# A change to a kernel

A Trainium2 kernel in Tile for eight cores. Each change is traced through the code before it is run; then its result is given, and at the end why.

## The kernel

This version passes the check below. Lines that stand in the diff are not repeated here, as marked.

~~~python
import math
import numpy as np
import ml_dtypes
import concourse.bass as bass
import concourse.tile as tile
from concourse import mybir
F = mybir.ActivationFunctionType
A = mybir.AluOpType
AX = mybir.AxisListType
BF = mybir.dt.bfloat16
F32 = mybir.dt.float32
F32R = mybir.dt.float32r
DEPTH = 6
GROUP = [list(range(8))]
SH = ("core_a", "core_b", "hbm")
def input_shard_spec():
    return {
        "L0_attn_x": (SH, None, None),
        "L1_attn_A_log": (SH, None),
        "L1_attn_B": (SH, None),
        "L1_attn_C": (SH, None),
        "L1_attn_Dp": (SH,),
        "L1_attn_dt": (SH,),
    }
def _spike_thresholds():
    def count(y):
        m, c = 0.0, 0
        for _ in range(5):
            m = 0.9 * m + y - (1.0 if m > 1.0 else 0.0)
            c += m > 1.0
        return c
    th = []
    for k in range(1, 6):
        lo, hi = 0.0, 4.0
        for _ in range(80):
            mid = 0.5 * (lo + hi)
            lo, hi = (lo, mid) if count(mid) >= k else (mid, hi)
        th.append(hi)
    return th
def _consts():
    bf = ml_dtypes.bfloat16
# ... lines 42 to 48 stand in the diff
    th = 2 * np.pi * (f + 0.25) / 512
    ang = l[:, :, None] * th[None, None, :]
    fwd = np.stack([np.cos(ang), np.sin(ang)], axis=1).reshape(128, 2 * 4 * 512).astype(bf)
    fp = (np.arange(4)[None, :] * 128 + p[:, None])
    lc = 4 * (np.arange(512) % 128) + np.arange(512) // 128
    ang2 = (2 * np.pi * (fp + 0.25) / 512)[:, :, None] * lc[None, None, :]
    inv = (np.stack([np.cos(ang2), np.sin(ang2)], axis=1) / 512).reshape(128, 2 * 4 * 512).astype(bf)
    return small, fwd, inv
def kernel(tc, ins, outs):
    nc = tc.nc
    small_np, fwd_np, inv_np = _consts()
    small_d = nc.inline_tensor(small_np, name="c_small")
# ... lines 61 to 67 stand in the diff
        tc.psum_pool(name="ps", bufs=1) as ps,
        nc.allow_low_precision(reason="bf16 branches"),
        nc.allow_non_contiguous_dma("weights"),
    ):
        V, S, G, T = nc.vector, nc.scalar, nc.gpsimd, nc.tensor
        def mm(out, lhsT, rhs, start=True, stop=True, **k):
            return T.matmul(out, lhsT, rhs, start=start, stop=stop, skip_group_check=True, **k)
        def bank(name, dt=F32, w=512):
# ... lines 76 to 235 stand in the diff
            for b in range(4):
# ... lines 237 to 334 stand in the diff
                T.transpose(p[:, k * 128:k * 128 + 128], src(k), I)
            o = cst.tile([128, n * 128], dt, name=name)
            V.tensor_copy(o[:], p[:, 0:n * 128])
            return o
        fcT = transposed(lambda k: fcw[:, k, :], 4, "fcT", F32R)
        pjT = transposed(lambda k: pjw[:, k * 128:k * 128 + 128], 4, "pjT", F32R)
        s4 = transposed(lambda k: sq5[:, (0, 2, 3, 4)[k], :], 4, "s4")
# ... lines 342 to 358 stand in the diff
        a1 = cst.tile([8, 2, 64], F32, name="a1")
        S.activation(a1[:], ssm[:, 0], F.Exp, scale=-1.0)
        dtb = dtt[:].unsqueeze(2).to_broadcast([8, 2, 64])
        ld = cst.tile([8, 2, 2, 64], F32, name="ld")
        V.tensor_tensor(ld[:, 0], a1[:], dtb, op=A.mult)
# ... lines 364 to 369 stand in the diff
        lt = cst.tile([128, 16], F32, name="lt")
        V.tensor_copy(lt[:], lt_p[:, 0:16])
# ... lines 372 to 380 stand in the diff
        for q in range(4):
            S.activation(eq4[:, q, :], lt[:, 0:8], F.Exp, scale=-float(q))
        for hh in range(2):
            sl = slice(64 * hh, 64 * hh + 64)
            for q in range(4):
                V.tensor_tensor(wq4[sl, :, hh, q], eq4[sl, q, :], lt[sl, 8:16], op=A.mult)
        kk_p = bgbank("kk_p")
        for dd in range(8):
            mm(kk_p[:, dd * 8:dd * 8 + 8], pwe[:, dd, :], wq4[:, dd].rearrange("p a b -> p (a b)"))
        kk = cst.tile([128, 4, 16], BF, name="kk")
        V.tensor_copy(kk[:].rearrange("p q (h d) -> p d h q", h=2), kk_p[:, 0:64].rearrange("p (d h q) -> p d h q", h=2, q=4))
        kf_p = bgbank("kf_p")
        for cs in range(2):
            for fb in range(4):
                sl = slice((cs * 4 + fb) * 16, (cs * 4 + fb) * 16 + 16)
                for q in range(4):
                    mm(kf_p[:, sl], fwd[:, cs, q, fb * 128:fb * 128 + 128], kk[:, q, :], start=q == 0, stop=q == 3 and cs == 1)
                if cs == 0:
                    mm(kf_p[:, sl], o1[0:1, :], dpr[:], start=False)
        kmine = cst.tile([128, 128], BF, name="kmine")
        V.tensor_copy(kmine[:], kf_p[:, 0:128])
        kall = cst.tile([128, 8, 128], BF, name="kall")
        with tc.collective(replica_groups=GROUP, shared_outs=[kall[:]], sems=1) as cc:
            (rk_,) = cc.sems
# ... lines 405 to 536 stand in the diff
~~~

## The check

Each version is built for the chip and then run in the instruction-level simulator with its race detector on. The run must end, and the outputs must be finite and agree with the reference within bounds. A version can fail by a data race, a semaphore race, a deadlock, NaN or inf, wrong values, a read of memory that it has not written, or a refusal by the build. The simulator fills memory that was never written with NaN and refuses most reads of bytes that still belong to an earlier tile. Tile gives a tile its slot at its first write; tiles of one tag take their slots in the order in which the code first writes them, while other ready work may be reordered; a deadlock over slots is found when the kernel is built.

## Change 1, to the kernel above

~~~diff
--- before.py
+++ after.py
@@ -42,7 +42,7 @@
     eye = np.eye(128, dtype=np.float32)
     cen = eye - 1.0 / 128
     blk = np.kron(np.eye(8), np.ones((16, 16))).astype(np.float32)
-    small = np.concatenate([eye, cen, blk, np.kron(np.eye(8), np.ones((16, 1)))], axis=1).astype(bf)
+    small = np.concatenate([eye, cen, blk, 0.5 * cen, np.kron(np.eye(8), np.ones((16, 1)))], axis=1).astype(bf)
     p = np.arange(128)
     f = np.arange(512)
     l = 4 * p[:, None] + np.arange(4)[None, :]
@@ -61,7 +61,7 @@
     fwd_d = nc.inline_tensor(fwd_np, name="c_fwd")
     inv_d = nc.inline_tensor(inv_np, name="c_inv")
     TH = _spike_thresholds()
-    HALVES = [(0, 256), (256, 256)]
+    H2 = range(2)
     with (
         tc.sbuf_pool(name="cst", bufs=1) as cst,
         tc.sbuf_pool(name="wrk", bufs=2) as wrk,
@@ -76,160 +76,187 @@
             return ps.tile([128, w], dt, name=name, tag="w", bufs=5)
         def bgbank(name, dt=F32, w=512):
             return ps.tile([128, w], dt, name=name, tag="bg", bufs=1)
+        def flat(ap):
+            return ap.rearrange("p a b -> p (a b)")
         S.preload_act_table_set("natural_log_exp_and_others")
+        def D(out, in_):
+            nc.sync.dma_start(out=out, in_=in_)
         x0 = cst.tile([128, 4, 128], BF, name="x0")
-        nc.sync.dma_start(out=x0[:], in_=ins["L0_attn_x"][0].rearrange("(p t) c -> p t c", t=4))
-        small = cst.tile([128, 392], BF, name="small")
-        nc.scalar.dma_start(out=small[:], in_=small_d[:, :])
-        I, C, BLK = small[:, 0:128], small[:, 128:256], small[:, 256:384]
-        rows = cst.tile([34, 128], BF, name="rows")
-        for k, n in enumerate(("ln1_w", "ln1_b", "bo", "ln2_w", "ln2_b")):
-            nc.sync.dma_start(out=rows[6 * k:6 * k + 6, :], in_=ins["L0_attn_" + n][:, :])
-        wqkv, wo2, w1 = [], [], []
-        for i in range(DEPTH):
-            a = cst.tile([128, 3, 128], BF, name=f"wqkv{i}")
-            b = cst.tile([128, 5, 128], BF, name=f"wo2_{i}")
-            c = cst.tile([128, 512], BF, name=f"w1_{i}")
-            wqkv.append(a), wo2.append(b), w1.append(c)
-        for i in range(DEPTH):
-            for j, n in enumerate(("wq", "wk", "wv")):
-                (nc.scalar if i == 0 else nc.sync).dma_start(out=wqkv[i][:, j, :], in_=ins["L0_attn_" + n][i])
-            nc.sync.dma_start(out=wo2[i][:, 0, :], in_=ins["L0_attn_wo"][i])
-            nc.sync.dma_start(out=w1[i][:], in_=ins["L0_attn_w1"][i])
-            nc.sync.dma_start(out=wo2[i][:, 1:5, :], in_=ins["L0_attn_w2"][i].rearrange("(b f) c -> f b c", b=4))
-        for k, n in enumerate(("L1_attn_bout", "L1_ffn_mu_r", "L1_ffn_mu_k")):
-            nc.gpsimd.dma_start(out=rows[30 + k:31 + k, :], in_=ins[n][:].unsqueeze(0))
-        nc.gpsimd.dma_start(out=rows[33:34, :], in_=ins["L1_attn_bin_"][:].unsqueeze(0))
+        D(x0[:], ins["L0_attn_x"][0].rearrange("(p t) c -> p t c", t=4))
+        small = cst.tile([128, 520], BF, name="small")
+        D(small[:], small_d[:, :])
+        I, C, BLK, CH, HB = small[:, 0:128], small[:, 128:256], small[:, 256:384], small[:, 384:512], small[:, 512:520]
+        rowsA = cst.tile([12, 128], BF, name="rowsA")
+        rowsB = cst.tile([22, 128], BF, name="rowsB")
+        wqkv = cst.tile([128, 6, 3, 128], BF, name="wqkv")
+        wo2 = cst.tile([128, 6, 5, 128], BF, name="wo2")
+        w1 = cst.tile([128, 6, 512], BF, name="w1")
+        L = lambda n: ins["L0_attn_" + n]
+        D(rowsA[0:6, :], L("ln1_w")[:, :])
+        for j, n in enumerate(("wq", "wk", "wv")):
+            D(wqkv[:, 0, j, :], L(n)[0])
+        D(rowsA[6:12, :], L("ln1_b")[:, :])
+        D(rowsB[0:6, :], L("ln2_w")[:, :])
+        D(rowsB[6:12, :], L("ln2_b")[:, :])
+        D(rowsB[12:18, :], L("bo")[:, :])
+        D(wo2[:, 0, 0, :], L("wo")[0])
+        D(w1[:, 0, :], L("w1")[0])
+        D(wo2[:, 0, 1:5, :], L("w2")[0].rearrange("(b f) c -> f b c", b=4))
+        for k, n in enumerate(("L1_attn_bout", "L1_ffn_mu_r", "L1_ffn_mu_k", "L1_attn_bin_")):
+            D(rowsB[18 + k:19 + k, :], ins[n][:].unsqueeze(0))
+        for j, n in enumerate(("wq", "wk", "wv")):
+            D(wqkv[:, 1:6, j, :], L(n)[1:6].rearrange("i p c -> p i c"))
+        D(wo2[:, 1:6, 0, :], L("wo")[1:6].rearrange("i p c -> p i c"))
+        D(w1[:, 1:6, :], L("w1")[1:6].rearrange("i p c -> p i c"))
+        for i in range(1, DEPTH):
+            D(wo2[:, i, 1:5, :], L("w2")[i].rearrange("(b f) c -> f b c", b=4))
         binr = cst.tile([1, 128], BF, name="binr")
-        nc.gpsimd.dma_start(out=binr[:], in_=ins["L1_attn_bin_"][:].unsqueeze(0))
+        D(binr[:], ins["L1_attn_bin_"][:].unsqueeze(0))
         dpr = cst.tile([1, 16], BF, name="dpr")
-        nc.gpsimd.dma_start(out=dpr[:], in_=ins["L1_attn_Dp"][:].unsqueeze(0))
+        D(dpr[:], ins["L1_attn_Dp"][:].unsqueeze(0))
         ssm = cst.tile([8, 3, 2, 64], BF, name="ssm")
         for k, n in enumerate(("A_log", "B", "C")):
-            nc.gpsimd.dma_start(out=ssm[:, k], in_=ins["L1_attn_" + n].rearrange("(h d) n -> d h n", h=2))
+            D(ssm[:, k], ins["L1_attn_" + n].rearrange("(h d) n -> d h n", h=2))
         dtt = cst.tile([8, 2], BF, name="dtt")
-        nc.gpsimd.dma_start(out=dtt[:], in_=ins["L1_attn_dt"][:].rearrange("(h d) -> d h", h=2))
+        D(dtt[:], ins["L1_attn_dt"][:].rearrange("(h d) -> d h", h=2))
         fcw = cst.tile([128, 4, 128], BF, name="fcw")
-        nc.gpsimd.dma_start(out=fcw[:], in_=ins["L0_ffn_W_fc"].rearrange("(b f) c -> f b c", b=4))
+        D(fcw[:], ins["L0_ffn_W_fc"].rearrange("(b f) c -> f b c", b=4))
         pjw = cst.tile([128, 512], BF, name="pjw")
-        nc.gpsimd.dma_start(out=pjw[:], in_=ins["L0_ffn_W_proj"][:, :])
+        D(pjw[:], ins["L0_ffn_W_proj"][:, :])
         sq5 = cst.tile([128, 5, 128], BF, name="sq5")
         for k, n in enumerate(("L1_attn_Win", "L1_attn_Wout", "L1_ffn_W_r", "L1_ffn_W_k", "L1_ffn_W_v")):
-            nc.gpsimd.dma_start(out=sq5[:, k], in_=ins[n][:, :])
+            D(sq5[:, k], ins[n][:, :])
         fwd = cst.tile([128, 2, 4, 512], BF, name="fwd")
-        nc.gpsimd.dma_start(out=fwd[:].rearrange("p a b c -> p (a b c)"), in_=fwd_d[:, :])
+        D(fwd[:].rearrange("p a b c -> p (a b c)"), fwd_d[:, :])
         inv = cst.tile([128, 2, 4, 512], BF, name="inv")
-        nc.gpsimd.dma_start(out=inv[:].rearrange("p a b c -> p (a b c)"), in_=inv_d[:, :])
-        eps = cst.tile([128, 1], F32, name="eps")
-        V.memset(eps[:], 1e-5)
-        eps25 = cst.tile([128, 1], F32, name="eps25")
-        V.memset(eps25[:], 25e-5)
-        oc = cst.tile([128, 1], BF, name="oc")
-        V.memset(oc[:], 1.0 / 128)
-        o1 = cst.tile([128, 128], BF, name="o1")
-        V.memset(o1[:], 1.0)
-        orow = cst.tile([1, 512], BF, name="orow")
-        V.memset(orow[:], 1.0)
-        HB = small[:, 384:392]
+        D(inv[:].rearrange("p a b c -> p (a b c)"), inv_d[:, :])
+        def const(name, v, dt=F32, w=1):
+            t = cst.tile([128, w], dt, name=name)
+            V.memset(t[:], v)
+            return t
+        eps = const("eps", 1e-5)
+        eps25 = const("eps25", 25e-5)
+        eps4 = const("eps4", 4e-5)
+        oc = const("oc", 1.0 / 128, BF)
+        o1 = const("o1", 1.0, BF, 128)
+        nth = cst.tile([128, 5], F32, name="nth")
+        for k in range(5):
+            V.memset(nth[:, k:k + 1], -float(TH[k]))
+        bs = cst.tile([128, 4, 6], F32, name="bs")
+        mv = cst.tile([128, 4, 2], F32, name="mv")
+        lv0 = cst.tile([128, 4], F32, name="lv0")
+        rs0 = cst.tile([128, 4], F32, name="rs0")
+        h0 = cst.tile([128, 4, 128], F32R, name="h0")
+        for h in H2:
+            sl = slice(2 * h, 2 * h + 2)
+            for t in (2 * h, 2 * h + 1):
+                V.bn_stats(bs[:, t, :], x0[:, t, :])
+            for t in (2 * h, 2 * h + 1):
+                V.bn_aggr(mv[:, t, :], bs[:, t, :])
+            S.activation(lv0[:, sl], mv[:, sl, 1], F.Ln, bias=eps[:, 0:1])
+            S.activation(rs0[:, sl], lv0[:, sl], F.Exp, scale=-0.5)
         Ir = cst.tile([128, 128], F32R, name="Ir")
         V.tensor_copy(Ir[:], I)
-        If = cst.tile([128, 128], F32, name="If")
-        G.tensor_copy(If[:], I)
-        vt_p = bank("vt_p", BF, 1024)
-        T.transpose(vt_p[:, 0:34], rows[:], I[0:34, 0:34])
-        vec = cst.tile([128, 34], F32, name="vec")
-        V.tensor_copy(vec[:], vt_p[:, 0:34])
-        vecb = cst.tile([128, 34], BF, name="vecb")
-        V.tensor_copy(vecb[:], vt_p[:, 0:34])
-        xt_p = bank("xt_p", BF, 1024)
         for t in range(4):
-            T.transpose(xt_p[:, t * 128:t * 128 + 128], x0[:, t, :], I)
-        x0T = cst.tile([128, 512], BF, name="x0T")
-        V.tensor_copy(x0T[:], xt_p[:, 0:512])
-        def lns(srcs, w=256, out_dt=BF, fine=False, e=eps, outs_=None):
-            nt = w // 128
-            n = len(srcs)
-            cp, sq, r, lv, rs, out = [], [], [], [], [], []
-            for h, src in enumerate(srcs):
-                c = wrk.tile([128, w], F32 if fine else BF, name="cp", tag=f"cp{h}{fine}")
-                V.tensor_copy(c[:], src)
-                cp.append(c)
-            for h in range(n):
-                q = wrk.tile([128, w], BF, name="sq", tag=f"sq{h}")
-                V.tensor_tensor(q[:], cp[h][:], cp[h][:], op=A.mult)
-                sq.append(q)
-            for h in range(n):
-                k = bank("lnr")
-                for t in range(nt):
-                    mm(k[:, w + t:w + t + 1], sq[h][:, t * 128:t * 128 + 128], oc[:])
-                r.append(k)
-            for h in range(n):
-                v = wrk.tile([128, nt], F32, name="lv", tag=f"lv{h}")
-                S.activation(v[:], r[h][:, w:w + nt], F.Ln, bias=e[:, 0:1])
-                lv.append(v)
-            for h in range(n):
-                v = wrk.tile([128, nt], F32R if fine else BF, name="rs", tag=f"rs{h}{fine}")
-                S.activation(v[:], lv[h][:], F.Exp, scale=-0.5)
-                rs.append(v)
-            for h in range(n):
-                for t in range(nt):
-                    mm(r[h][:, t * 128:t * 128 + 128], rs[h][:, t:t + 1].to_broadcast([128, 128]), Ir[:] if fine else I)
-            for h in range(n):
-                o = outs_[h] if outs_ else wrk.tile([128, w], out_dt, name="xn", tag=f"xn{h}{out_dt}")[:]
-                if len(o.shape) == 3:
-                    V.tensor_tensor(o, cp[h][:].rearrange("p (a b) -> p a b", a=nt), r[h][:, 0:w].rearrange("p (a b) -> p a b", a=nt), op=A.mult)
+            V.tensor_scalar(h0[:, t, :], x0[:, t, :], mv[:, t, 0:1], rs0[:, t:t + 1], op0=A.subtract, op1=A.mult)
+        Z = []
+        for h in H2:
+            z = ps.tile([128, 512], F32, name=f"Z{h}", tag="Z", bufs=2)
+            for t in range(2):
+                mm(z[:, t * 128:t * 128 + 128], h0[:, 2 * h + t, :], Ir[:], start=t == 0)
+            Z.append(z)
+        ZA = [z[:, 0:256] for z in Z]
+        def columns(rows, n, name):
+            p = bgbank(name + "_p", BF, 1024)
+            T.transpose(p[:, 0:n], rows[:], I[0:n, 0:n])
+            v = cst.tile([128, n], F32, name=name)
+            V.tensor_copy(v[:], p[:, 0:n])
+            b = cst.tile([128, n], BF, name=name + "b")
+            V.tensor_copy(b[:], p[:, 0:n])
+            return v, b
+        vA, vAb = columns(rowsA, 12, "vA")
+        def ln(h, src, cb=None, out=None, fine=False, e=eps):
+            cp = wrk.tile([128, 256], F32 if fine else BF, name="cp", tag=f"cp{h}{fine}")
+            sq = wrk.tile([128, 256], BF, name="sq", tag=f"sq{h}")
+            def copy():
+                if cb is None:
+                    V.tensor_copy(cp[:], src)
                 else:
-                    V.tensor_tensor(o, cp[h][:], r[h][:, 0:w], op=A.mult)
-                out.append(o)
+                    V.tensor_scalar(cp[:], src, cb, None, op0=A.add)
+            if h == 0:
+                S.activation(sq[:], src, F.Square, bias=0.0 if cb is None else cb)
+                copy()
+            else:
+                copy()
+                V.tensor_tensor(sq[:], cp[:], cp[:], op=A.mult)
+            r = bank("lnr")
+            for t in range(2):
+                mm(r[:, 256 + t:257 + t], sq[:, t * 128:t * 128 + 128], oc[:])
+            lv = wrk.tile([128, 2], F32, name="lv", tag=f"lv{h}")
+            S.activation(lv[:], r[:, 256:258], F.Ln, bias=e[:, 0:1])
+            rs = wrk.tile([128, 2], F32R if fine else BF, name="rs", tag=f"rs{h}{fine}")
+            S.activation(rs[:], lv[:], F.Exp, scale=-0.5)
+            for t in range(2):
+                mm(r[:, t * 128:t * 128 + 128], rs[:, t:t + 1].to_broadcast([128, 128]), Ir[:] if fine else I)
+            if out is None:
+                out = wrk.tile([128, 256], F32R if fine else BF, name="xn", tag=f"xn{h}{fine}")[:]
+            a, b = cp[:], r[:, 0:256]
+            if len(out.shape) == 3:
+                a, b = (v.rearrange("p (a b) -> p a b", a=2) for v in (a, b))
+            V.tensor_tensor(out, a, b, op=A.mult)
             return out
         def prep_a(i):
-            l1w, l1b = vec[:, i:i + 1], vecb[:, 6 + i:7 + i]
+            wf = cst.tile([128, 3, 128], BF, name=f"wf{i}")
             E = V if i == 0 else G
-            wf = cst.tile([128, 3, 128], BF, name=f"wf{i}")
-            E.tensor_scalar(wf[:].rearrange("p a b -> p (a b)"), wqkv[i][:].rearrange("p a b -> p (a b)"), l1w, 1.0, op0=A.mult, op1=A.mult)
-            return dict(wf=wf)
-        def prep_b(i, d):
-            l1b, bo = vecb[:, 6 + i:7 + i], vecb[:, 12 + i:13 + i]
-            l2w, l2b = vec[:, 18 + i:19 + i], vecb[:, 24 + i:25 + i]
+            E.tensor_scalar(flat(wf[:]), flat(wqkv[:, i]), vA[:, i:i + 1], 1.0, op0=A.mult, op1=A.mult)
+            pb = bgbank("pq")
+            mm(pb[:, 0:1], wqkv[:, i, 0, :], vAb[:, 6 + i:7 + i])
+            mm(pb[:, 1:2], wqkv[:, i, 2, :], vAb[:, 6 + i:7 + i])
+            bq = cst.tile([128, 2], F32, name=f"bq{i}")
+            V.tensor_copy(bq[:], pb[:, 0:2])
+            return dict(wf=wf, bq=bq)
+        def prep_b(i, d, cb):
             E = V if i == 0 else G
+            l2w, l2b, bo = vB[:, i:i + 1], vBb[:, 6 + i:7 + i], vBb[:, 12 + i:13 + i]
             woc = cst.tile([128, 5, 128], BF, name=f"woc{i}")
             smm = wrk.tile([128, 5], F32, name="smm")
             if i == 0:
                 sm = wrk.tile([128, 5], F32, name="sm")
-                V.tensor_reduce(sm[:], wo2[i][:], axis=AX.X, op=A.add)
+                V.tensor_reduce(sm[:], wo2[:, i], axis=AX.X, op=A.add)
                 V.tensor_scalar(smm[:], sm[:], 1.0 / 128, None, op0=A.mult)
+                V.tensor_tensor(woc[:], wo2[:, i], smm[:].unsqueeze(2).to_broadcast([128, 5, 128]), op=A.subtract)
             else:
                 tr = wrk.tile([128, 5, 128], F32, name="tr")
-                src, k, at = wo2[i][:], 64, 0
+                src, k, at = wo2[:, i], 64, 0
                 while k >= 1:
                     dst = tr[:, :, at:at + k]
                     G.tensor_tensor(dst, src[:, :, 0:k], src[:, :, k:2 * k], op=A.add)
                     src, at, k = dst, at + k, k // 2
                 G.tensor_scalar(smm[:].unsqueeze(2), src, 1.0 / 128, 1.0, op0=A.mult, op1=A.mult)
-            E.tensor_tensor(woc[:], wo2[i][:], smm[:].unsqueeze(2).to_broadcast([128, 5, 128]), op=A.subtract)
+                G.tensor_tensor(woc[:], wo2[:, i], smm[:].unsqueeze(2).to_broadcast([128, 5, 128]), op=A.subtract)
             w1f = cst.tile([128, 512], BF, name=f"w1f{i}")
-            E.tensor_scalar(w1f[:], w1[i][:], l2w, 0.99, op0=A.mult, op1=A.mult)
+            E.tensor_scalar(w1f[:], w1[:, i], l2w, 0.99, op0=A.mult, op1=A.mult)
             pb = bgbank("pb")
-            mm(pb[:, 0:1], wqkv[i][:, 0, :], l1b)
-            mm(pb[:, 1:2], wqkv[i][:, 2, :], l1b)
             for b in range(4):
-                mm(pb[:, 2 + b:3 + b], w1[i][:, b * 128:b * 128 + 128], l2b)
-            bc = cst.tile([128, 6], F32, name=f"bc{i}")
-            V.tensor_copy(bc[:, 0:2], pb[:, 0:2])
-            V.tensor_scalar(bc[:, 2:6], pb[:, 2:6], 0.99, None, op0=A.mult)
+                mm(pb[:, b:b + 1], w1[:, i, b * 128:b * 128 + 128], l2b)
+            b1 = cst.tile([128, 4], F32, name=f"b1{i}")
+            V.tensor_scalar(b1[:], pb[:, 0:4], 0.99, None, op0=A.mult)
             bb = wrk.tile([128, 5], BF, name="bb")
-            V.tensor_copy(bb[:], pb[:, 1:6])
-            mm(pb[:, 128:256], bb[:, 0:1].to_broadcast([128, 128]), woc[:, 0, :], stop=False)
-            mm(pb[:, 128:256], bo.to_broadcast([128, 128]), C, start=False)
+            V.tensor_copy(bb[:, 0:4], pb[:, 0:4])
+            V.tensor_copy(bb[:, 4:5], d["bq"][:, 1:2])
+            mm(pb[:, 8:9], woc[:, 0, :], bb[:, 4:5], stop=False)
+            mm(pb[:, 8:9], C, bo, start=False)
             for b in range(4):
-                mm(pb[0:1, 256:384], bb[:, 1 + b:2 + b], woc[:, 1 + b, :], start=b == 0, stop=b == 3)
-            brow = cst.tile([128, 128], BF, name=f"brow{i}")
-            V.tensor_scalar(brow[:], pb[:, 128:256], 0.125, None, op0=A.mult)
-            frow = cst.tile([1, 128], BF, name=f"frow{i}")
-            V.tensor_scalar(frow[:], pb[0:1, 256:384], 0.01, None, op0=A.mult)
+                mm(pb[:, 9:10], woc[:, 1 + b, :], bb[:, b:b + 1], start=b == 0, stop=b == 3)
+            cbs = cst.tile([128, 2], F32, name=f"cbs{i}")
+            if cb is None:
+                V.tensor_copy(cbs[:, 0:1], pb[:, 8:9])
+            else:
+                V.tensor_tensor(cbs[:, 0:1], pb[:, 8:9], cb, op=A.add)
+            V.scalar_tensor_tensor(cbs[:, 1:2], pb[:, 9:10], 0.01, cbs[:, 0:1], op0=A.mult, op1=A.add)
             pt = bgbank("pt", BF, 1024)
             for b in range(4):
-                T.transpose(pt[:, b * 128:b * 128 + 128], w1[i][:, b * 128:b * 128 + 128], I)
+                T.transpose(pt[:, b * 128:b * 128 + 128], w1[:, i, b * 128:b * 128 + 128], I)
             w1t = wrk.tile([128, 512], BF, name="w1t")
             S.activation(w1t[:], pt[:, 0:512], F.Copy)
             pl = bgbank("pl")
@@ -237,98 +264,83 @@
                 mm(pl[:, 0:128], w1t[:, b * 128:b * 128 + 128], woc[:, 1 + b, :], start=b == 0, stop=b == 3)
             lin = cst.tile([128, 128], BF, name=f"lin{i}")
             V.tensor_scalar(lin[:], pl[:, 0:128], l2w, 0.01, op0=A.mult, op1=A.mult)
-            d.update(w1f=w1f, woc=woc, bc=bc, brow=brow, frow=frow, lin=lin)
-        H2 = range(2)
+            d.update(w1f=w1f, woc=woc, b1=b1, lin=lin, ca=cbs[:, 0:1], cf=cbs[:, 1:2])
         P = [prep_a(0)]
-        xcs = []
-        for o, w in HALVES:
-            xc = bank("xc")
-            mm(xc[:, 0:w], C, x0T[:, o:o + w])
-            xcs.append(xc[:, 0:w])
-        z0 = lns(xcs, out_dt=F32R, fine=True)
-        Z = []
-        for h in H2:
-            z = ps.tile([128, 512], F32, name=f"Z{h}", tag="Z", bufs=2)
-            mm(z[:, 0:256], Ir[:], z0[h])
-            Z.append(z)
-        ZA = [z[:, 0:256] for z in Z]
-        prep_b(0, P[0])
-        P.append(prep_a(1))
+        vs = [cst.tile([128, 2, 128], BF, name=f"vs{h}") for h in H2]
+        vB = vBb = None
         for i in range(DEPTH):
             d = P[i]
-            wf, bc = d["wf"], d["bc"]
-            xn = lns(ZA)
-            kp, vp = bank("kp"), bank("vp")
-            qp = []
+            wf = d["wf"]
+            cb = P[i - 1]["cf"] if i else None
+            kq, vp, ek, eq = [], [], [], []
+            for h in H2:
+                x = ln(h, ZA[h], cb)
+                q, v = bank("kq"), bank("vp")
+                kq.append(q), vp.append(v)
+                e1 = wrk.tile([128, 256], BF, name="eq", tag=f"eq{h}")
+                e2 = wrk.tile([128, 256], BF, name="ek", tag=f"ek{h}")
+                eq.append(e1), ek.append(e2)
+                def qside():
+                    mm(q[:, 256:512], wf[:, 0, :], x, start=h == 0)
+                    return lambda: S.activation(e1[:], q[:, 256:512], F.Exp, bias=d["bq"][:, 0:1])
+                def kside():
+                    for t in range(2):
+                        mm(q[:, t * 128:t * 128 + 128], x[:, t * 128:t * 128 + 128], wf[:, 1, :], start=h == 1 and t == 0)
+                    return lambda: S.activation(e2[:], q[:, 0:256], F.Exp)
+                order = (qside, kside) if h == 0 else (kside, qside)
+                acts = [f() for f in order]
+                for a in acts:
+                    a()
+                for t in range(2):
+                    mm(v[:, t * 128:t * 128 + 128], x[:, t * 128:t * 128 + 128], wf[:, 2, :], start=t == 0)
+                V.tensor_copy(flat(vs[h][:]), v[:, 0:256])
+            if i == 0:
+                vB, vBb = columns(rowsB, 22, "vB")
+                prep_b(0, d, None)
+            cx = bank("cx")
             for h in H2:
                 for t in range(2):
-                    c = h * 256 + t * 128
-                    mm(kp[:, c:c + 128], xn[h][:, t * 128:t * 128 + 128], wf[:, 1, :])
-                for t in range(2):
-                    c = h * 256 + t * 128
-                    mm(vp[:, c:c + 128], xn[h][:, t * 128:t * 128 + 128], wf[:, 2, :])
-                q = bank("qp")
-                mm(q[:, 0:256], wf[:, 0, :], xn[h])
-                qp.append(q)
-            ek = wrk.tile([128, 512], BF, name="ek")
-            vs = wrk.tile([128, 512], BF, name="vs")
-            eq = []
-            for h in H2:
-                S.activation(ek[:, h * 256:h * 256 + 256], kp[:, h * 256:h * 256 + 256], F.Exp)
-                V.tensor_copy(vs[:, h * 256:h * 256 + 256], vp[:, h * 256:h * 256 + 256])
-                e_ = wrk.tile([128, 256], BF, name="eq", tag=f"eq{h}")
-                S.activation(e_[:], qp[h][:, 0:256], F.Exp, bias=bc[:, 0:1])
-                eq.append(e_)
-            cx = bank("cx")
-            for t in range(4):
-                mm(cx[:, 0:128], vs[:, t * 128:t * 128 + 128], ek[:, t * 128:t * 128 + 128], start=t == 0, stop=t == 3)
-            for t in range(4):
-                mm(cx[:, 128:129], ek[:, t * 128:t * 128 + 128], o1[:, 0:1], start=t == 0, stop=t == 3)
+                    mm(cx[:, 0:128], vs[h][:, t, :], ek[h][:, t * 128:t * 128 + 128], start=h == 0 and t == 0)
             for h in H2:
                 for t in range(2):
-                    mm(qp[h][:, 256 + 8 * t:264 + 8 * t], eq[h][:, t * 128:t * 128 + 128], HB)
-            rse, qn = [], []
-            for h in H2:
-                r_ = wrk.tile([128, 16], F32, name="rq", tag=f"rq{h}")
-                V.reciprocal(r_[:], qp[h][:, 256:272])
-                x_ = wrk.tile([128, 16, 16], BF, name="rse", tag=f"rse{h}")
-                G.tensor_copy(x_[:], r_[:].unsqueeze(2).to_broadcast([128, 16, 16]))
-                rse.append(x_)
+                    mm(cx[:, 128:129], ek[h][:, t * 128:t * 128 + 128], o1[:, 0:1], start=False)
             cm = wrk.tile([128, 128], BF, name="cm")
             V.tensor_tensor(cm[:], cx[:, 0:128], BLK, op=A.mult)
             rk = wrk.tile([128, 1], F32, name="rk")
             V.reciprocal(rk[:], cx[:, 128:129])
-            mm(cx[:, 256:384], cm[:], d["woc"][:, 0, :])
+            mm(cx[:, 256:384], cm[:], d["woc"][:, 0, :], start=False)
+            M = wrk.tile([128, 128], BF, name="M")
+            V.tensor_scalar(M[:], cx[:, 256:384], rk[:, 0:1], 1.0, op0=A.mult, op1=A.mult)
             for h in H2:
                 for t in range(2):
-                    mm(qp[h][:, t * 128:t * 128 + 128], rse[h][:, 8 * t:8 * t + 8, :].rearrange("p a b -> p (a b)"), I)
-            M = wrk.tile([128, 128], BF, name="M")
-            V.scalar_tensor_tensor(M[:], cx[:, 256:384], rk[:, 0:1], d["brow"][:], op0=A.mult, op1=A.add)
+                    mm(vp[h][:, 256 + 8 * t:264 + 8 * t], eq[h][:, t * 128:t * 128 + 128], HB, start=t == 0)
+                r_ = wrk.tile([128, 16], F32, name="rq", tag=f"rq{h}")
+                V.reciprocal(r_[:], vp[h][:, 256:272])
+                x_ = wrk.tile([128, 16, 16], BF, name="rse", tag=f"rse{h}")
+                V.tensor_copy(x_[:], r_[:].unsqueeze(2).to_broadcast([128, 16, 16]))
+                for t in range(2):
+                    mm(vp[h][:, t * 128:t * 128 + 128], flat(x_[:, 8 * t:8 * t + 8, :]), I, start=False)
+                n_ = wrk.tile([128, 256], BF, name="qn", tag=f"qn{h}")
+                V.tensor_tensor(n_[:], eq[h][:], vp[h][:, 0:256], op=A.mult)
+                mm(ZA[h], M[:], n_[:], start=False)
             for h in H2:
-                n_ = wrk.tile([128, 256], BF, name="qn", tag=f"qn{h}")
-                V.tensor_tensor(n_[:], eq[h][:], qp[h][:, 0:256], op=A.mult)
-                mm(ZA[h], M[:], n_[:], start=False)
-            x2 = lns(ZA)
-            for h in H2:
-                mm(ZA[h], d["lin"][:], x2[h], start=False)
-                mm(ZA[h], d["frow"][:], orow[0:1, 0:256], start=False)
-            for b in range(4):
+                x = ln(h, ZA[h], d["ca"])
                 hss = []
-                for h in H2:
+                for b in range(4):
                     hp = bank("hp")
-                    mm(hp[:, 0:256], d["w1f"][:, b * 128:b * 128 + 128], x2[h])
+                    mm(hp[:, 0:256], d["w1f"][:, b * 128:b * 128 + 128], x)
                     hs = wrk.tile([128, 256], BF, name="hs", tag=f"hs{h}", bufs=4)
-                    if b == 2 and h == 1:
-                        V.tensor_scalar(hs[:], hp[:, 0:256], bc[:, 2 + b:3 + b], 0.0, op0=A.add, op1=A.max)
+                    if (b + h) % 2:
+                        V.tensor_scalar(hs[:], hp[:, 0:256], d["b1"][:, b:b + 1], 0.0, op0=A.add, op1=A.max)
                     else:
-                        S.activation(hs[:], hp[:, 0:256], F.Relu, bias=bc[:, 2 + b:3 + b])
+                        S.activation(hs[:], hp[:, 0:256], F.Relu, bias=d["b1"][:, b:b + 1])
                     hss.append(hs)
-                for h in H2:
-                    mm(ZA[h], d["woc"][:, 1 + b, :], hss[h][:], start=False)
+                mm(ZA[h], d["lin"][:], x, start=False)
+                for b in range(4):
+                    mm(ZA[h], d["woc"][:, 1 + b, :], hss[b][:], start=False)
             if i + 1 < DEPTH:
-                prep_b(i + 1, P[i + 1])
-            if i + 2 < DEPTH:
-                P.append(prep_a(i + 2))
+                P.append(prep_a(i + 1))
+                prep_b(i + 1, P[i + 1], d["cf"])
         def transposed(src, n, name, dt=BF):
             p = bgbank(name + "_p", BF, 1024)
             for k in range(n):
@@ -342,17 +354,20 @@
         winT, wrT, wkT, wvT = (s4[:, k * 128:k * 128 + 128] for k in range(4))
         po = bgbank("po")
         mm(po[:, 0:128], sq5[:, 1, :], C)
-        mm(po[0:1, 128:256], vecb[:, 30:31], C)
+        mm(po[:, 128:129], C, vBb[:, 18:19], start=False)
+        mm(po[:, 256:384], o1[0:1, :], binr[:], start=False)
         woutT = cst.tile([128, 128], BF, name="woutT")
         V.tensor_copy(woutT[:], po[:, 0:128])
-        boutr = cst.tile([1, 128], BF, name="boutr")
-        V.tensor_copy(boutr[:], po[0:1, 128:256])
+        boutc = cst.tile([128, 1], F32, name="boutc")
+        V.tensor_copy(boutc[:], po[:, 128:129])
+        binb = cst.tile([128, 128], BF, name="binb")
+        V.tensor_copy(binb[:], po[:, 256:384])
         mixes = []
-        for k, wt in ((31, wrT), (32, wkT)):
+        for k, wt in ((19, wrT), (20, wkT)):
             a = cst.tile([128, 128], BF, name=f"mixa{k}")
-            V.tensor_scalar(a[:], wt, vec[:, k:k + 1], None, op0=A.mult)
+            V.tensor_scalar(a[:], wt, vB[:, k:k + 1], None, op0=A.mult)
             om = cst.tile([128, 1], F32, name=f"om{k}")
-            V.tensor_scalar(om[:], vec[:, k:k + 1], -1.0, 1.0, op0=A.mult, op1=A.add)
+            V.tensor_scalar(om[:], vB[:, k:k + 1], -1.0, 1.0, op0=A.mult, op1=A.add)
             b = cst.tile([128, 128], BF, name=f"mixb{k}")
             V.tensor_scalar(b[:], wt, om[:, 0:1], None, op0=A.mult)
             mixes.append((a, b))
@@ -364,6 +379,8 @@
         cb = cst.tile([8, 2, 64], F32, name="cb")
         V.tensor_tensor(cb[:], ssm[:, 1], ssm[:, 2], op=A.mult)
         V.tensor_tensor(ld[:, 1], cb[:], dtb, op=A.mult)
+        If = cst.tile([128, 128], F32, name="If")
+        G.tensor_copy(If[:], I)
         lt_p = bgbank("lt_p")
         for k in range(2):
             T.transpose(lt_p[:, 8 * k:8 * k + 8], ld[:, k].rearrange("d h n -> d (h n)"), If[0:8, 0:8])
@@ -372,9 +389,10 @@
         io = cst.tile([128, 128], F32, name="io")
         G.iota(io[:], [[4, 128]], base=0, channel_multiplier=0, allow_small_or_imprecise_dtypes=True)
         pw = cst.tile([128, 8, 128], F32, name="pw")
-        V.tensor_tensor(pw[:], lt[:, 0:8].unsqueeze(2).to_broadcast([128, 8, 128]), io[:].unsqueeze(1).to_broadcast([128, 8, 128]), op=A.mult)
+        G.tensor_tensor(pw[:], lt[:, 0:8].unsqueeze(2).to_broadcast([128, 8, 128]), io[:].unsqueeze(1).to_broadcast([128, 8, 128]), op=A.mult)
         pwe = cst.tile([128, 8, 128], F32R, name="pwe")
-        S.activation(pwe[:], pw[:], F.Exp, scale=-1.0)
+        for k in range(4):
+            S.activation(pwe[:, 2 * k:2 * k + 2], pw[:, 2 * k:2 * k + 2], F.Exp, scale=-1.0)
         wq4 = cst.tile([128, 8, 2, 4], F32R, name="wq4")
         V.tensor_scalar(wq4[:].rearrange("p a b c -> p (a b c)"), io[:, 0:64], 0.0, None, op0=A.mult)
         eq4 = cst.tile([128, 4, 8], F32, name="eq4")
@@ -405,132 +423,154 @@
             n_ = cc.remote_dma_broadcast_einops(kall[:], kmine[:], remote_sem=rk_, repeat="R p f -> S p R f")
             cc.wait_inc(rk_, n_, acquire=[kall[:]])
         kv = kall[:].rearrange("p r (s d) -> p s r d", s=8)
-        kfs = cst.tile([128, 8, 8, 16], BF, name="kfs")
-        G.tensor_copy(kfs[:], kv)
-        KR = kfs[:, 0:4].rearrange("p a b c -> p (a b c)")
-        KI = kfs[:, 4:8].rearrange("p a b c -> p (a b c)")
-        def keep(k, dt=F32R):
-            return [cst.tile([128, 256], dt, name=f"t{k}_{h}")[:] for h in H2]
-        t1 = lns(ZA, fine=True, outs_=keep(1))
-        XA = []
-        for h, (o, w) in enumerate(HALVES):
+        KRR = cst.tile([128, 4, 2, 128], BF, name="KRR")
+        KII = cst.tile([128, 4, 2, 128], BF, name="KII")
+        for cs in H2:
+            G.tensor_copy(KRR[:, :, cs, :].rearrange("p s (r d) -> p s r d", r=8), kv[:, 0:4])
+            G.tensor_copy(KII[:, :, cs, :].rearrange("p s (r d) -> p s r d", r=8), kv[:, 4:8])
+        xt_p = bgbank("xt_p", BF, 1024)
+        for t in range(4):
+            T.transpose(xt_p[:, t * 128:t * 128 + 128], x0[:, t, :], I)
+        x0T = cst.tile([128, 512], BF, name="x0T")
+        V.tensor_copy(x0T[:], xt_p[:, 0:512])
+        def keep(k, h, dt=F32R):
+            return cst.tile([128, 256], dt, name=f"t{k}_{h}")[:]
+        t1, t2, t3, XA = [], [], [], []
+        for h in H2:
+            t1.append(ln(h, ZA[h], P[5]["cf"], keep(1, h), fine=True))
             x = ps.tile([128, 512], F32, name=f"X{h}", tag="Z", bufs=2)
-            mm(x[:, 0:w], C, x0T[:, o:o + w], stop=False)
-            mm(x[:, 0:w], Ir[:], t1[h], start=False)
-            XA.append(x[:, 0:w])
-        z = lns(XA, out_dt=F32R, fine=True)
+            mm(x[:, 0:256], C, x0T[:, h * 256:h * 256 + 256], stop=False)
+            mm(x[:, 0:256], Ir[:], t1[h], start=False)
+            XA.append(x[:, 0:256])
         h2s = [[], []]
-        for b in range(4):
-            for h in H2:
+        for h in H2:
+            z = ln(h, XA[h], fine=True)
+            for b in range(4):
                 hp = bank("hp2")
-                mm(hp[:, 0:256], fcT[:, b * 128:b * 128 + 128], z[h])
+                mm(hp[:, 0:256], fcT[:, b * 128:b * 128 + 128], z)
+                h2 = wrk.tile([128, 256], F32R, name="h2", tag=f"h2{h}", bufs=4)
                 hr = wrk.tile([128, 256], F32, name="hr", tag=f"hr{h}")
                 S.activation(hr[:], hp[:, 0:256], F.Relu)
-                h2 = wrk.tile([128, 256], F32R, name="h2", tag=f"h2{h}", bufs=4)
-                if b % 2:
-                    S.activation(h2[:], hr[:], F.Square)
-                else:
-                    V.tensor_tensor(h2[:], hr[:], hr[:], op=A.mult)
+                (G if b == 1 else V).tensor_tensor(h2[:], hr[:], hr[:], op=A.mult)
                 h2s[h].append(h2)
         yp = [bank("yp") for h in H2]
-        for b in range(4):
-            for h in H2:
+        cn = [bank("cnt") for h in H2]
+        for h in H2:
+            for b in range(4):
                 mm(yp[h][:, 0:256], pjT[:, b * 128:b * 128 + 128], h2s[h][b][:], start=b == 0, stop=b == 3)
-        cn = [bank("cnt") for h in H2]
         for k in range(5):
             for h in H2:
                 sk = wrk.tile([128, 256], BF, name="sk", tag=f"sk{h}", bufs=3)
-                V.tensor_scalar(sk[:], yp[h][:, 0:256], float(TH[k]), None, op0=A.is_gt)
-                mm(cn[h][:, 0:256], C, sk[:], start=k == 0, stop=k == 4)
-        t2 = lns([c[:, 0:256] for c in cn], e=eps25, outs_=keep(2))
-        for h in H2:
+                if h == 0:
+                    V.tensor_scalar(sk[:], yp[h][:, 0:256], float(TH[k]), None, op0=A.is_gt)
+                else:
+                    S.activation(sk[:], yp[h][:, 0:256], F.Sign, bias=nth[:, k:k + 1])
+                mm(cn[h][:, 0:256], (C, CH)[h], sk[:], start=k == 0, stop=k == 4)
+        for h in H2:
+            t2.append(ln(h, cn[h][:, 0:256], None, keep(2, h), e=eps25))
             mm(XA[h], Ir[:], t2[h], start=False)
-        z = lns(XA)
         u = wrk.tile([128, 4, 128], BF, name="u")
-        up = bank("up")
-        for h in H2:
-            for t in range(2):
-                tt = 2 * h + t
-                mm(up[:, tt * 128:tt * 128 + 128], z[h][:, t * 128:t * 128 + 128], winT, stop=False)
-                mm(up[:, tt * 128:tt * 128 + 128], o1[0:1, :], binr[:], start=False)
-            S.activation(u[:, 2 * h:2 * h + 2].rearrange("p a b -> p (a b)"), up[:, h * 256:h * 256 + 256], F.Copy)
-        us = []
-        for cs in range(2):
-            p = bank("uf%d" % cs)
-            for fb in range(4):
-                for t in range(4):
-                    mm(p[:, fb * 128:fb * 128 + 128], fwd[:, cs, t, fb * 128:fb * 128 + 128], u[:, t, :], start=t == 0, stop=t == 3)
-            sb = wrk.tile([128, 512], BF, name="ufs", tag="ufs%d" % cs)
-            S.activation(sb[:], p[:], F.Copy)
-            us.append(sb)
-        pr = [wrk.tile([128, 512], BF, name=f"pr{k}") for k in range(4)]
-        V.tensor_tensor(pr[0][:], us[0][:], KR, op=A.mult)
-        V.tensor_tensor(pr[2][:], us[0][:], KI, op=A.mult)
-        V.tensor_tensor(pr[1][:], us[1][:], KI, op=A.mult)
-        yr = wrk.tile([128, 512], BF, name="yr")
-        yi = wrk.tile([128, 512], BF, name="yi")
-        V.tensor_tensor(yr[:], pr[0][:], pr[1][:], op=A.subtract)
-        V.tensor_tensor(pr[3][:], us[1][:], KR, op=A.mult)
-        V.tensor_tensor(yi[:], pr[2][:], pr[3][:], op=A.add)
+        for h in H2:
+            z = ln(h, XA[h])
+            up = bank("up")
+            for t in range(2):
+                mm(up[:, t * 128:t * 128 + 128], z[:, t * 128:t * 128 + 128], winT, start=t == 0)
+            V.tensor_tensor(u[:, 2 * h:2 * h + 2], up[:, 0:256].rearrange("p (a b) -> p a b", a=2), binb[:].unsqueeze(1).to_broadcast([128, 2, 128]), op=A.add)
         yts = [bank("yt") for h in H2]
-        for cs, y in ((0, yr), (1, yi)):
-            for h, (o, w) in enumerate(HALVES):
-                for fb in range(4):
-                    mm(yts[h][:, 0:w], y[:, fb * 128:fb * 128 + 128], inv[:, cs, fb, o:o + w], start=cs == 0 and fb == 0, stop=cs == 1 and fb == 3)
-        ops = []
+        for g in H2:
+            p = bank("uf")
+            for fb in range(2):
+                for cs in range(2):
+                    at = (2 * fb + cs) * 128
+                    for t in range(4):
+                        f0 = (2 * g + fb) * 128
+                        mm(p[:, at:at + 128], fwd[:, cs, t, f0:f0 + 128], u[:, t, :], start=t == 0 and fb == 0 and cs == 0)
+            us = wrk.tile([128, 2, 2, 128], BF, name="us")
+            S.activation(us[:].rearrange("p a b c -> p (a b c)"), p[:], F.Copy)
+            pa = wrk.tile([128, 2, 2, 128], BF, name="pa")
+            pb = wrk.tile([128, 2, 2, 128], BF, name="pb")
+            V.tensor_tensor(pa[:], us[:], KRR[:, 2 * g:2 * g + 2], op=A.mult)
+            V.tensor_tensor(pb[:], us[:], KII[:, 2 * g:2 * g + 2], op=A.mult)
+            yr = wrk.tile([128, 2, 128], BF, name="yr")
+            yi = wrk.tile([128, 2, 128], BF, name="yi")
+            V.tensor_tensor(yr[:], pa[:, :, 0], pb[:, :, 1], op=A.subtract)
+            V.tensor_tensor(yi[:], pa[:, :, 1], pb[:, :, 0], op=A.add)
+            for cs, y in ((0, yr), (1, yi)):
+                for h in H2:
+                    for fb in range(2):
+                        mm(yts[h][:, 0:256], y[:, fb, :], inv[:, cs, 2 * g + fb, h * 256:h * 256 + 256], start=g == 0 and cs == 0 and fb == 0)
         for h in H2:
             ys = wrk.tile([128, 256], BF, name="ys", tag=f"ys{h}")
             S.activation(ys[:], yts[h][:, 0:256], F.Copy)
             op_ = bank("op")
-            mm(op_[:, 0:256], woutT[:], ys[:], stop=False)
-            mm(op_[:, 0:256], boutr[:], orow[0:1, 0:256], start=False)
-            ops.append(op_[:, 0:256])
-        t3 = lns(ops, outs_=keep(3))
-        for h in H2:
+            mm(op_[:, 0:256], woutT[:], ys[:])
+            t3.append(ln(h, op_[:, 0:256], boutc[:, 0:1], keep(3, h)))
             mm(XA[h], Ir[:], t3[h], start=False)
         z3 = wrk.tile([128, 4, 130], BF, name="z3")
         V.memset(z3[:, 3, 0:2], 0.0)
-        lns(XA, outs_=[z3[:, 0:2, 2:130], z3[:, 2:4, 2:130]])
-        fin = []
-        for (a, b), name in zip(mixes, ("r", "k")):
-            p = bank("mx" + name)
-            mm(p[:, 0:256], a[:], z3[:, 0:2, 2:130], stop=False)
-            mm(p[:, 128:384], b[:], z3[:, 0:2, 2:130], start=False, stop=False)
-            mm(p[:, 256:512], a[:], z3[:, 2:4, 2:130], start=False, stop=False)
-            mm(p[:, 384:512], b[:], z3[:, 2, 2:130], start=False, stop=False)
-            mm(p[:, 0:128], b[:], z3[:, 3, 1:129], start=False)
-            fin.append(p)
-        kr = wrk.tile([128, 512], BF, name="kr")
-        S.activation(kr[:], fin[1][:], F.Relu)
-        k2 = wrk.tile([128, 512], BF, name="k2")
-        V.tensor_tensor(k2[:], kr[:], kr[:], op=A.mult)
-        rg = wrk.tile([128, 512], F32, name="rg")
-        S.activation(rg[:], fin[0][:], F.Tanh, scale=0.5)
-        rg2 = wrk.tile([128, 512], F32, name="rg2")
-        V.tensor_scalar(rg2[:], rg[:], 0.5, 0.5, op0=A.mult, op1=A.add)
-        ocs = []
-        for h, (o, w) in enumerate(HALVES):
-            vp2 = bank("vp2")
-            mm(vp2[:, 0:w], wvT, k2[:, o:o + w])
-            ov = wrk.tile([128, w], BF, name="ov", tag=f"ov{h}")
-            V.tensor_tensor(ov[:], vp2[:, 0:w], rg2[:, o:o + w], op=A.mult)
-            oc_ = bank("occ")
-            mm(oc_[:, 0:w], C, ov[:])
-            ocs.append(oc_[:, 0:w])
-        t4 = lns(ocs, outs_=keep(4))
-        mine = wrk.tile([128, 4, 128], BF, name="mine")
-        for h in H2:
-            fo = bank("fo")
-            for t in range(2):
-                tt = 2 * h + t
+        for h in H2:
+            ln(h, XA[h], None, z3[:, 2 * h:2 * h + 2, 2:130])
+        cur = lambda s: z3[:, s, 2:130]
+        prv = lambda s: z3[:, s - 1, 2:130] if s else z3[:, 3, 1:129]
+        (ra, rb), (ka, kb) = mixes
+        mine = [cst.tile([128, 256], BF, name=f"mine{h}") for h in H2]
+        bsb, rps, ovs, st = [None, None], [None, None], [None, None], [None, None]
+        for h in (1, 0):
+            fo = bgbank("fo")
+            for t in range(2):
                 dst = fo[:, t * 128:t * 128 + 128]
-                mm(dst, I, x0[:, tt, :], stop=False)
-                for k, tk in enumerate((t1, t2, t3, t4)):
-                    mm(dst, tk[h][:, t * 128:t * 128 + 128], Ir[:], start=False, stop=k == 3)
-            S.activation(mine[:, 2 * h:2 * h + 2, :].rearrange("p a b -> p (a b)"), fo[:, 0:256], F.Copy)
-        every = cst.tile([128, 8, 512], BF, name="every")
-        with tc.collective(replica_groups=GROUP, shared_outs=[every[:]], sems=1) as cc:
-            (recv,) = cc.sems
-            n_ = cc.remote_dma_broadcast_einops(every[:], mine[:].rearrange("p a b -> p (a b)"), remote_sem=recv, repeat="R p f -> S p R f")
-            cc.wait_inc(recv, n_, acquire=[every[:]])
-        nc.sync.dma_start(out=outs[0].rearrange("b (p t) c -> p b (t c)", t=4), in_=every[:])
+                mm(dst, I, x0[:, 2 * h + t, :], start=t == 0)
+                for tk in (t1, t2, t3):
+                    mm(dst, tk[h][:, t * 128:t * 128 + 128], Ir[:], start=False)
+            b_ = wrk.tile([128, 256], F32, name="bsb", tag=f"bsb{h}")
+            S.activation(b_[:], fo[:, 0:256], F.Copy)
+            bsb[h] = b_
+        for h in (1, 0):
+            rp, kp = bank("rp"), bank("kp")
+            rps[h] = rp
+            for t in range(2):
+                s_ = 2 * h + t
+                dst = kp[:, t * 128:t * 128 + 128]
+                mm(dst, ka[:], cur(s_), start=t == 0)
+                mm(dst, kb[:], prv(s_), start=False)
+            for t in range(2):
+                s_ = 2 * h + t
+                dst = rp[:, t * 128:t * 128 + 128]
+                mm(dst, cur(s_), ra[:], start=t == 0)
+                mm(dst, prv(s_), rb[:], start=False)
+            k2 = wrk.tile([128, 256], BF, name="k2", tag=f"k2{h}")
+            kr = wrk.tile([128, 256], BF, name="kr", tag=f"kr{h}")
+            S.activation(kr[:], kp[:, 0:256], F.Relu)
+            V.tensor_tensor(k2[:], kr[:], kr[:], op=A.mult)
+            rg = wrk.tile([128, 256], F32, name="rg", tag=f"rg{h}")
+            S.activation(rg[:], rp[:, 0:256], F.Tanh, scale=0.5)
+            vv = bank("vv")
+            for t in range(2):
+                mm(vv[:, t * 128:t * 128 + 128], k2[:, t * 128:t * 128 + 128], wvT, start=t == 0)
+            ov = wrk.tile([128, 2, 128], F32, name="ov", tag=f"ov{h}")
+            V.scalar_tensor_tensor(flat(ov[:]), rg[:], 1.0, vv[:, 0:256], op0=A.add, op1=A.mult)
+            ovs[h] = ov
+        S.preload_act_table_set("natural_log_exp_and_others")
+        for h in (1, 0):
+            ov = ovs[h]
+            b6 = wrk.tile([128, 2, 6], F32, name="b6", tag=f"b6{h}")
+            m2 = wrk.tile([128, 2, 2], F32, name="m2", tag=f"m2{h}")
+            for t in range(2):
+                V.bn_stats(b6[:, t, :], ov[:, t, :])
+            for t in range(2):
+                V.bn_aggr(m2[:, t, :], b6[:, t, :])
+            l_ = wrk.tile([128, 2], F32, name="l4", tag=f"l4{h}")
+            S.activation(l_[:], m2[:, :, 1], F.Ln, bias=eps4[:, 0:1])
+            r_ = wrk.tile([128, 2], F32, name="r4", tag=f"r4{h}")
+            S.activation(r_[:], l_[:], F.Exp, scale=-0.5)
+            t4 = cst.tile([128, 2, 128], F32, name=f"t4_{h}")
+            for t in range(2):
+                V.tensor_scalar(t4[:, t, :], ov[:, t, :], m2[:, t, 0:1], r_[:, t:t + 1], op0=A.subtract, op1=A.mult)
+            V.tensor_tensor(mine[h][:], flat(t4[:]), bsb[h][:], op=A.add)
+        every = [cst.tile([128, 8, 256], BF, name=f"every{h}") for h in H2]
+        with tc.collective(replica_groups=GROUP, shared_outs=[every[1][:], every[0][:]], sems=2) as cc:
+            n_ = [cc.remote_dma_broadcast_einops(every[h][:], mine[h][:], remote_sem=cc.sems[h], repeat="R p f -> S p R f") for h in (1, 0)]
+            for h in (1, 0):
+                cc.wait_inc(cc.sems[h], n_[1 - h], acquire=[every[h][:]])
+        for h in (1, 0):
+            nc.sync.dma_start(out=outs[0].rearrange("b (p t) c -> p b t c", t=4)[:, :, 2 * h:2 * h + 2, :], in_=every[h][:].rearrange("p r (t c) -> p r t c", t=2))
~~~

### Trace

1. The diff in order.
- `small` grows to 520 columns (adds `0.5 * cen`, and `HB` moves to 512:520). `HALVES` becomes `H2`.
- Loads all go to `nc.sync`. `rows` splits into `rowsA` (12) and `rowsB` (22). The weights become three large tiles.
- The input norm uses `bn_stats`. `Z` is written by two matmuls per half. `columns` uses tag "bg".
- `lns` becomes `ln`, one half at a time, with a bias column `cb`. `brow`/`frow` become columns `ca`/`cf`.
- The attention banks become `kq`, `vp`, `cx`, with mixed `start` flags. The MLP runs per half.
- `po` holds three results. `pw` moves to G, and `pwe` is exponentiated in four parts.
- `KRR`/`KII` replace `kfs`. The spike counts use `Sign` and `CH` for half 1. The frequency product runs in two groups `g`.
- The tail is token-major. The final broadcast has two halves and `sems=2`.

2. Constants and rows. The columns are eye 0:128, cen 128:256, blk 256:384, half-cen 384:512 and heads 512:520. The slices of `small` match. In `rowsB`, 0-5 is ln2_w, 6-11 ln2_b, 12-17 bo, 18 bout, 19 mu_r, 20 mu_k and 21 bin. `prep_b` reads `vB[:, i]`, `vBb[:, 6+i]` and `vBb[:, 12+i]`. `boutc` reads 18 and the mixes read 19 and 20. All agree, and all 22 rows are written before the transpose.

3. Loads on `nc.sync`. Could one of them need a cast, which the Trainium skill allows only from GpSimd? `x0`, the L0 attention weights and their rows already came through sync or scalar into bf16 tiles. `fwd_np` is `.astype(bf)`. The dtypes of the L1 inputs and the L0_ffn weights are not printed, so nothing shown makes a cast. The slices `[1:6]` give [128, 5, 128] and [128, 5, 512] on both sides.

4. Input norm. `h0` is (x - mean) * rs per token. `mm(z[...], h0[:, 2h+t, :], Ir[:], start=t == 0)` transposes it to channels by tokens. Does t=1 with `start=False` add to stale data? By the Trainium skill on PSUM, the first flagged matmul clears the bits of the whole bank on the written quadrants. Columns 128:256 are therefore overwritten and their bits set. Later `mm(ZA[h], ..., start=False)` then adds. No other start touches that bank.

5. `ln`, h=0: ACT squares `src` with the bias while V copies the same PSUM bank. Could these collide? Tile serialises two engines on one bank of a tensor. In `r`, columns 256 and 257 are read by Ln before columns 0:256 are restarted. A restart clears bits, not data. The final multiply has one PSUM input. The bias columns are centred (`C` on bo, centred `woc`), so dropping the mean stays valid.

6. Bias chain. For i=0, `ca` = woc^T·bv + C·bo and `cf` = `ca` + 0.01·pb[:, 9]. For i=1, `prep_b(1, P[1], d["cf"])` adds P[0]'s `cf`, and the loop reads `P[i-1]["cf"]`. For i=5 the last `ln` uses `P[5]["cf"]`. Since Z no longer receives these rows, each bias is counted once. In `pb`, column 8 completes its two-matmul group before column 9's `start` clears the bits.

7. `kq`. For h=0 `qside` comes first with start True, then `kside` t=0 and t=1 with False into cleared columns. For h=1 `kside` t=0 starts and `qside` has `start=h == 0`, which is False. Each order has exactly one start, and it comes first. The closures are called inside the same trip, so `q`, `x` and `e1` are current.

8. `vp` and `cx`. `vp` holds v, then `start=t == 0` on columns 256:264 clears the bank, and columns 0:256 are rewritten with False. Is v still needed? `V.tensor_copy(flat(vs[h][:]), v[:, 0:256])` comes earlier in program order, and the dependency on that bank holds the matmul. In `cx` the start is at h=0, t=0. Column 128 is overwritten once and then gains three adds. Columns 256:384 are clear and overwritten. Two TensorE writes to one bank keep queue order under Tile, and matmuls complete in program order.

9. Slots. Tag "w" has 5, "bg" 1 and "Z" 2, which makes eight banks. One layer takes lnr0, kq0, vp0, lnr1, kq1. vp1 then needs lnr0, which is done after `x`. `cx` needs kq0 or lnr1, both done without `cx`. In the spike stage yp0, yp1, cn0, cn1 and one lnr make five. The second lnr waits for lnr0 or a yp, and both finish alone. In the tail, kp, rp and vv for h=1, then kp and rp for h=0, make five. The sixth waits for the first kp, which Relu frees. X0 takes Z0's slot after half 0's `ln`, and X1 takes Z1's. On "bg" no tile waits for a later "bg" tile. No cycle appears.

10. Spikes, half 1. Sign is 2g - 1, so 0.5·C·(2g - 1) = C·g - 0.5·C·1. The entries 127/128 and 1/128 are exact in bf16, so C·1 = 0. The halved entries are exact too. Values agree with half 0.

11. Frequency stage. `p` has one start at g's first matmul. The other three column groups begin on clear bits. `pa[:, :, 0] - pb[:, :, 1]` is U0·KR - U1·KI, and `yi` is U1·KR + U0·KI, as before. `yts` start only at g=0, cs=0, fb=0. `KRR` and `KII` are filled for both `cs`. The `po` columns 128 and 256:384 follow its flagged first matmul.

12. Tail. `prv(0)` is `z3[:, 3, 1:129]`, whose column 1 is zeroed by the memset and whose columns 2:129 come from `ln` for half 1. Both halves of z3 are written before the loop. `cur` as lhsT gives tokens by channels for r, and `k2` as lhsT does the same for v. `ov` is twice the gated value, and `eps4` = 4e-5 scales eps by four, so the norm is unchanged. `fo` adds x0, t1, t2 and t3.

13. Broadcast. `n_` is built in order (1, 0), so `n_[1 - h]` gives n_[0] for h=1 and n_[1] for h=0. Could one half's arrivals meet the other's wait? Each half uses its own `cc.sems[h]` and its own tile, and each wait acquires that tile before the output DMA. The output view `[:, :, 2h:2h+2, :]` matches [128, 8, 2, 128].

14. Operands on G (`pw`, `KRR`, `h2` for b=1, `If`) all lie in SBUF. New V instructions have at most one PSUM tensor. `binb` is broadcast along the free dimension.

15. Weighing: no step leaves a fault standing. The riskiest new access is the reuse of `vp[h]` with `start=t == 0` on columns 256:264 and unflagged writes to 0:256. The bank-wide clear and the earlier `vs` copy close it. The remaining doubt is the unprinted input dtypes and the two-semaphore collective. The forecast is a pass.

Verdict before the run: it passes the check (chance of passing: 77 in 100).

### Result

The version passed the check.

## Why change 1 passed

A near version produced NaN or inf:

~~~text
concourse.bass_interp.WorkerFailure: Worker process crashed during simulation: 1 (exit code 1), 2 (exit code 1), 3 (exit code 1), 4 (exit code 1), 5 (exit code 1), 6 (exit code 1), 7 (exit code 1), 8 (exit code 1)
Worker 1 raised bass_rust.NonfiniteError: vB_p_276 has 128 nan elements, 4.3478260869565215%
(The other workers' errors are in this exception's `raised`, and on stderr.)
~~~

From that version to this one:

~~~diff
--- before.py
+++ after.py
@@ -88,5 +88,5 @@
         I, C, BLK, CH, HB = small[:, 0:128], small[:, 128:256], small[:, 256:384], small[:, 384:512], small[:, 512:520]
         rowsA = cst.tile([12, 128], BF, name="rowsA")
-        rowsB = cst.tile([23, 128], BF, name="rowsB")
+        rowsB = cst.tile([22, 128], BF, name="rowsB")
         wqkv = cst.tile([128, 6, 3, 128], BF, name="wqkv")
         wo2 = cst.tile([128, 6, 5, 128], BF, name="wo2")
@@ -296,5 +296,5 @@
                 V.tensor_copy(flat(vs[h][:]), v[:, 0:256])
             if i == 0:
-                vB, vBb = columns(rowsB, 23, "vB")
+                vB, vBb = columns(rowsB, 22, "vB")
                 prep_b(0, d, None)
             cx = bank("cx")
~~~

It holds because `rowsB` has exactly as many rows as the loads fill. Three six-row loads of `ln2_w`, `ln2_b` and `bo` fill rows 0 to 17. The loop `D(rowsB[18 + k:19 + k, :], ins[n][:].unsqueeze(0))` over four names fills 18 to 21. That makes 22, which matches `rowsB = cst.tile([22, 128], BF, name="rowsB")` and `columns(rowsB, 22, "vB")`.

The near version differs only in those two lines, with 23 in place of 22, so row 22 had no writer. The stated check fills unwritten memory with NaN. `T.transpose(p[:, 0:n], rows[:], I[0:n, 0:n])` with n = 23 turned that row into one column of `vB_p`. The message counts 128 nan elements at 4.3478260869565215%, which is 128 of 128 × 23 = 2944, or one column in 23. The message stops at that PSUM tile. Apart from the two copies in `columns`, which read `p[:, 0:n]` whole, no printed line reads column 22; the highest one read as a vector is 20.

The rule comes from the check's text: every byte of a tile that is transposed whole, and whose result is then read whole as here, needs a writer. The passing version's size meets it.

On a chip. No chip run of this version is shown, and a pass in the simulator leaves that open.

The trace in hindsight. The forecast was right. Step 2 decided it: it lists the rows as 0-5, 6-11, 12-17, 18, 19, 20 and 21, and closes with "all 22 rows are written before the transpose". A recount gives 3 × 6 + 4 = 22, so the near version's 23 is the fault that step would catch. Step 15 names the reuse of `vp[h]` as riskiest; the run of the near version shows that the row count was a more exposed place, though step 2 had closed it. Step 3 rested on dtypes that are not printed, and the pass settles that no load on `nc.sync` was refused. The pass also settles step 15's doubt over the two-semaphore collective, in the simulator only.

To carry over. When a change splits or resizes a tile filled row by row and then transposed whole, add up the rows that the loads write and compare the sum with both the declared size and the count given to the transpose.
